# A change to a kernel

A Trainium2 kernel in raw Bass. Each change is traced through the code before it is run; then its result is given, and at the end why.

## The inputs

From the reference program:

~~~python
kernel_name = 'mk_decoder_preln_d1_seqx_r4_6ab490'
~~~

The reference program's inputs, by name, type and shape:

~~~text
x: float32 [8, 256, 512]
ctx_2048: float32 [8, 256, 512]
L0_attn_w_qkv: float32 [1536, 512]
L0_attn_w_out: float32 [512, 512]
L0_xattn_encoding: float32 [2, 1, 1, 512, 16]
L0_xattn_Wq: float32 [256, 256]
L0_xattn_bq: float32 [256]
L0_xattn_Wk: float32 [256, 256]
L0_xattn_bk: float32 [256]
L0_xattn_Wv: float32 [256, 256]
L0_xattn_bv: float32 [256]
L0_xattn_Wm: float32 [256, 256]
L0_xattn_bm: float32 [256]
L0_ffn_Wg: float32 [16, 512]
L0_ffn_W1: float32 [16, 352, 512]
L0_ffn_W3: float32 [16, 352, 512]
L0_ffn_W2: float32 [16, 512, 352]
L0_ffn_Ws1: float32 [704, 512]
L0_ffn_Ws3: float32 [704, 512]
L0_ffn_Ws2: float32 [512, 704]
~~~

## The kernel

This version passes the check below. Parts that the changes do not touch are left out, as marked.

~~~python
import numpy as np
import concourse.bass as bass
from concourse import mybir
from contextlib import ExitStack
P = 128
B, S, D = 8, 256, 512
T = B * S
NT = T // P
H = 16
G = 512
DC = D // P
HD = D // H
CH = S
CC = CH // P
XHD = CH // H
E, GR, EG = 16, 4, 4
# ... lines 17 to 19 left out
I = 352
IC = (I + P - 1) // P
IP = IC * P
I_ROWS = [min(P, I - c * P) for c in range(IC)]
EW = 2 * DC * I
WC = EW + IC * D
# ... lines 26 to 45 left out
AX = mybir.AxisListType
# ... lines 47 to 63 left out
def layer_norm(nc, name, x_sb, xn, ident, rows=None, source=None, before=lambda block: None, after=lambda block: None):
    with ExitStack() as ctx:
        sb = lambda n, s, d: ctx.enter_context(nc.sbuf_tensor(f"{name}_{n}", s, d))
        sem = lambda n: ctx.enter_context(nc.semaphore(f"{name}_{n}"))
# ... lines 68 to 72 left out
        pair = sb("pair", [P, 4, 2, D], F16)
# ... lines 74 to 87 left out
        def _(dve):
# ... lines 89 to 97 left out
            nc.vector.tensor_scalar(std[:, :], moments[:, :, 1], EPS, None, ALU.add).then_inc(moments_ready, 1)
# ... lines 99 to 105 left out
            def keep_rows(t):
                dve.wait_ge(low_ready, t + 1)
                nc.vector.tensor_copy(rows[:, t, :, :], pair[:, t % 4, :, :]).then_inc(row_kept, 1)
            normalise(0)
            normalise(1)
            for t in range(NT):
# ... lines 112 to 114 left out
                nc.vector.tensor_tensor(pair[:, t % 4, 1, :], norm[:, t % 4, :], pair[:, t % 4, 0, :],
                                        ALU.subtract).then_inc(low_ready, 1)
                if rows is not None and t:
                    keep_rows(t - 1)
            if rows is not None:
                keep_rows(NT - 1)
        @block.scalar
        def _(act):
# ... lines 123 to 129 left out
            for t in range(NT):
                act.wait_ge(norm_ready, t + 1)
                if t >= 4:
                    act.wait_ge(turn_ready, t - 3)
                    if rows is not None:
                        act.wait_ge(row_kept, t - 3)
                nc.scalar.activation(pair[:, t % 4, 0, :], norm[:, t % 4, :], ACT.Copy).then_inc(high_ready, 1)
# ... lines 137 to 141 left out
        def _(pe):
            for t in range(NT):
# ... lines 144 to 146 left out
                for h in range(2):
                    for c in range(DC):
                        last = nc.tensor.transpose(turned[:, t % 4, h, c, :],
                                                   pair[:, t % 4, h, c * P:(c + 1) * P], ident[:, :])
                last.then_inc(turn_ready, 1)
        after(block)
class WeightSplit:
# ... lines 154 to 167 left out
    def programs(self, block, jobs, arrived, done):
# ... lines 169 to 174 left out
        def _(act):
            for n, (_dram, raw, pair) in enumerate(jobs):
                act.wait_ge(loaded[n], arrived[n])
                nc.scalar.activation(pair[0], raw, ACT.Copy).then_inc(high_ready, 1)
        @block.gpsimd
        def _(pool):
            for n, (_dram, raw, pair) in enumerate(jobs):
                pool.wait_ge(high_ready, done + n + 1)
                nc.gpsimd.tensor_tensor(pair[1], raw, pair[0], ALU.subtract).then_inc(low_ready, 1)
def self_attention(nc, split, x_sb, ident, x_dram, wqkv_dram, wout_dram, slot_rows, slot_outs, cleared):
    SCALE = float(HD) ** -0.5
    with ExitStack() as ctx:
        sb = lambda n, s, d: ctx.enter_context(nc.sbuf_tensor(f"sa_{n}", s, d))
        pb = lambda n, s, d: ctx.enter_context(nc.psum_tensor(f"sa_{n}", s, d))
        sem = lambda n: ctx.enter_context(nc.semaphore(f"sa_{n}"))
# ... lines 190 to 206 left out
        qs = sb("qs", [P, H, G], F16)
        ks = sb("ks", [P, H, G], F16)
        v = sb("v", [P, 4, D], F32)
        ones = sb("ones", [P, HD], F32)
        mx = sb("mx", [P, 4, H], F32)
        nm = sb("nm", [P, 4, H], F16)
        nmf = sb("nmf", [P, 4, H], F32)
        mt = sb("mt", [H, G], F16)
        pt = sb("pt", [P, 4, 2, G], F32)
# ... lines 216 to 220 left out
        sc = pb("sc", [P, 4, G], F32)
# ... lines 222 to 225 left out
        spilled, stacked, maxed, score_done = sem("spilled"), sem("stacked"), sem("maxed"), sem("score_done")
        neg_ready, mt_done, mt_ready, row_loaded = sem("neg_ready"), sem("mt_done"), sem("mt_ready"), sem("row_loaded")
        st_done, exp_done, pv_done, norm_done = sem("st_done"), sem("exp_done"), sem("pv_done"), sem("norm_done")
        y_high, y_low, dve_chain = sem("y_high"), sem("y_low"), sem("dve_chain")
        UNITS, SCORES, PAIRS = 16, 24, 16
# ... lines 231 to 233 left out
        with nc.Block() as block:
# ... lines 235 to 252 left out
            def _(dve):
                nc.vector.memset(ks[PB:PR, :, :], 1.0).then_inc(made_f, 1)
        block = ctx.enter_context(nc.Block())
        @block.tensor
        def _(pe):
            with pe.Fori(0, T // G) as g:
# ... lines 259 to 268 left out
                for bb in range(2):
                    for hq in range(4):
                        for part in range(3):
                            if n >= 4:
                                pe.wait_ge(maxed, SCORES * g + n - 3)
                            bank = sc[:, n % 4, :]
# ... lines 275 to 279 left out
                            for k in range(heads):
                                h = 4 * hq + (2 * (part - 1) if part else 0) + k
                                last = nc.tensor.matmul(bank[:, k * keys:(k + 1) * keys],
                                                        qs[0:QB, h, q0:q0 + P],
                                                        ks[0:QB, h, bb * S:bb * S + keys],
                                                        start=False, stop=(k == heads - 1), skip_group_check=True)
                            last.then_inc(score_done, 1)
# ... lines 287 to 289 left out
                mtp = pv[0:H, 0:G // 2].bitcast(F16)
# ... lines 291 to 293 left out
                def transposed_scores(p):
                    hq, bb, jj = p // 4, p // 2 % 2, p % 2
                    if p >= 2:
                        pe.wait_ge(exp_done, PAIRS * g + p - 1)
                    for i in range(2):
                        h, bank = 4 * hq + 2 * jj + i, sc[:, 2 * (p % 2) + i, :]
                        k0 = bb * S
                        nc.tensor.matmul(bank[:, 0:3 * P], identb[:, :], maskt[:, :, :].rearrange("p a c -> p (a c)"),
                                         start=True, stop=False, skip_group_check=True)
                        nc.tensor.matmul(bank[:, 0:S], ks[0:PR, h, k0:k0 + P], qs[0:PR, h, k0:k0 + S],
                                         start=False, stop=False, skip_group_check=True)
                        last = nc.tensor.matmul(bank[:, S:S + P], ks[0:PR, h, k0 + P:k0 + S],
                                                qs[0:PR, h, k0 + P:k0 + S], start=False, stop=True,
                                                skip_group_check=True)
                    last.then_inc(st_done, 1)
                def values(qd):
                    hq, bb = qd // 2, qd % 2
                    pe.wait_ge(exp_done, PAIRS * g + 2 * qd + 2)
# ... lines 312 to 315 left out
                    for out, values_of in zip(weighed(hq), (True, False)):
                        for kt in range(2):
                            for j in range(4):
                                pr = pt[:, (2 * qd + j // 2) % 4, j % 2, :]
                                lhs = v[:, 2 * bb + kt, (4 * hq + j) * HD:(4 * hq + j + 1) * HD] if values_of \
                                    else ones[:, :]
                                cols = slice(bb * S, bb * S + S) if kt == 0 else slice(bb * S + P, bb * S + S)
                                last = nc.tensor.matmul(out[j * HD:(j + 1) * HD, cols], lhs,
                                                        pr[:, 0:S] if kt == 0 else pr[:, S:S + P],
                                                        start=(kt == 0), stop=(kt == 1), skip_group_check=True,
# ... lines 326 to 330 left out
                for qd in range(8):
                    for p in (2 * qd + 2, 2 * qd + 3):
                        if p < PAIRS:
                            transposed_scores(p)
                    values(qd)
# ... lines 336 to 339 left out
        def _(dve):
            dve.sem_inc(proj_free, 2)
            dve.sem_inc(norm_done, 1)
            with dve.Fori(0, T // G) as g:
# ... lines 344 to 352 left out
                for bb in range(2):
                    for hq in range(4):
                        for part in range(3):
                            dve.wait_ge(score_done, SCORES * g + n + 1)
                            if part == 0:
                                out, heads = mx[:, 2 * bb, 4 * hq:4 * hq + 4], 4
                            else:
                                h0 = 4 * hq + 2 * (part - 1)
                                out, heads = mx[:, 2 * bb + 1, h0:h0 + 2], 2
                            nc.vector.reduce_max(out, sc[:, n % 4, :].rearrange("p (h k) -> p h k", h=heads),
                                                 AX.X).then_inc(maxed, 1)
                            n += 1
                dve.wait_ge(maxed, SCORES * g + SCORES)
                link.then_wait(nc.vector.tensor_scalar(nmf[:, :, :], mx[:, :, :], -1.0, M_CLAMP, ALU.mult, ALU.min))
                nc.vector.tensor_scalar(nm[:, :, :], nmf[:, :, :], -M_CLAMP, None, ALU.max).then_inc(neg_ready, 1)
                for hq in range(4):
# ... lines 369 to 371 left out
                    values, sums = weighed(hq)
# ... lines 373 to 375 left out
                    nc.vector.tensor_tensor(yf[:, hq % 2, :], values, rden[:, :], ALU.mult).then_inc(norm_done, 1)
                for t in range(4):
                    dve.wait_ge(proj_done, UNITS * g + 12 + t + 1)
                    nc.vector.tensor_tensor(x_sb[:, 4 * g + t, :], proj[:, t % 2, :], x_sb[:, 4 * g + t, :],
                                            ALU.add).then_inc(proj_free, 1)
                assert link.n == DVE_LINKS
        @block.scalar
        def _(act):
            with act.Fori(0, T // G) as g:
# ... lines 385 to 388 left out
                nc.scalar.activation(mt[:, :], pv[0:H, 0:G // 2].bitcast(F16), ACT.Copy).then_inc(mt_ready, 1)
# ... lines 390 to 392 left out
                for p in range(PAIRS):
                    act.wait_ge(st_done, PAIRS * g + p + 1)
                    if p >= 4:
                        act.wait_ge(pv_done, 8 * g + p // 2 - 1)
                    nc.scalar.activation(pt[:, p % 4, :, 0:3 * P], sc[:, 2 * (p % 2):2 * (p % 2) + 2, 0:3 * P],
                                         ACT.Exp, scale=SCALE).then_inc(exp_done, 1)
# ... lines 399 to 410 left out
        def _(sp):
            with sp.Fori(0, T // G) as g:
                for side in range(2):
# ... lines 414 to 418 left out
                    tile, parts = (ks, (0, 1, 0)) if side else (qs, (0, 0, 1))
# ... lines 420 to 423 left out
                zero = lambda rows, z: sp.dma_start(
                    rows.rearrange("(a p) n -> p a n", p=P),
                    z.rearrange("p (o n) -> p o n", o=1).to_broadcast([P, rows.shape[0] // P, z.shape[1]])
# ... lines 427 to 432 left out
                sp.dma_start(qs[PB:PR, :, :], mt[:, :]).then_inc(row_loaded, 16)
def row_moments(nc, name, x_sb, mean, rstd, beside):
    with ExitStack() as ctx:
        sb = lambda n, s, d: ctx.enter_context(nc.sbuf_tensor(f"{name}_{n}", s, d))
        sem = lambda n: ctx.enter_context(nc.semaphore(f"{name}_{n}"))
# ... lines 438 to 444 left out
        def _(dve):
# ... lines 446 to 452 left out
            nc.vector.tensor_scalar(std[:, :], moments[:, :, 1], EPS, None, ALU.add).then_inc(moments_ready, 1)
            link(nc.vector.tensor_copy(mean[:, :], moments[:, :, 0]))
            dve.wait_ge(std_ready, 1)
            nc.vector.reciprocal(rstd[:, :], std[:, :])
        @block.scalar
        def _(act):
            act.wait_ge(moments_ready, 1)
            nc.scalar.activation(std[:, :], std[:, :], ACT.Sqrt).then_inc(std_ready, 1)
def cross_attention(nc, split, x_sb, ctx_dram, enc_dram, w_dram, b_dram, bv_dram, wm_dram, bm_dram, we_dram, we_pairs):
    SCALE = float(XHD) ** -0.5
    PAIRS, QUADS, GROUPS, SLOTS = H // 2, 16, 4, 3
# ... lines 464 to 471 stand in the diff
        for what, ahead, k in USERS:
            if 0 <= t + ahead < B:
                before[what, t + ahead, k] = len(before)
    with ExitStack() as ctx:
        sb = lambda n, s, d: ctx.enter_context(nc.sbuf_tensor(f"ca_{n}", s, d))
        pb = lambda n, s, d: ctx.enter_context(nc.psum_tensor(f"ca_{n}", s, d))
        sem = lambda n: ctx.enter_context(nc.semaphore(f"ca_{n}"))
# ... lines 479 to 499 left out
        bv = sb("bv", [P, H, XHD], F32)
# ... lines 501 to 504 left out
        qs = sb("qs", [P, SLOTS, PAIRS, G], F16)
        ks = sb("ks", [P, SLOTS, PAIRS, G], F16)
        va = sb("va", [P, 2, 4, H, 2 * XHD], F32)
        identh = sb("identh", [P, P], F16)
        mx = sb("mx", [P, GROUPS, 4, 4], F32)
# ... lines 510 to 512 left out
        pt = sb("pt", [P, 8, G], F32)
# ... lines 514 to 520 left out
        sc = pb("sc", [P, RING, G], F32)
        st = pb("st", [P, RING, G], F32)
# ... lines 523 to 528 left out
        spilled, stacked, maxed = sem("spilled"), sem("stacked"), sem("maxed")
        score_done, st_done = [sem(f"score_done{a}") for a in range(2)], [sem(f"st_done{a}") for a in range(2)]
        neg_ready = sem("neg_ready")
        row_loaded = [sem(f"row_loaded{g}") for g in range(GROUPS)]
        exp_done, pv_done, norm_done = sem("exp_done"), sem("pv_done"), sem("norm_done")
# ... lines 534 to 538 left out
        with nc.Block() as block:
# ... lines 540 to 558 left out
            def _(dve):
                one_pair = float(np.array([1, 1], np.float16).view(np.float32)[0])
                nc.vector.memset(ks[:, :, :, :].rearrange("p s h n -> p (s h n)").bitcast(F32), one_pair
# ... lines 562 to 565 left out
                nc.vector.tensor_scalar(sign[:, :], signi[:, :], 2.0, -1.0, ALU.mult, ALU.add).then_inc(made, 1)
# ... lines 567 to 574 left out
        def _(pe):
# ... lines 576 to 579 left out
            def project(u, e):
# ... lines 581 to 585 left out
                free("project", e, u)
# ... lines 587 to 589 left out
            def values(kt, c):
                free("values", c, kt)
                split_product(nc, proj[:, 0:CH], lambda a, k: cx[:, c % 2, a, k, kt * P:(kt + 1) * P],
                              lambda p, k: w[:, p, 2, k, :], CC).then_inc(filled, 1)
            def turn_maxima(g, c):
                pe.wait_ge(neg_ready, GROUPS * c + g + 1)
                free("maxima", c, g)
                mtp = proj[0:4, 0:G // 2].bitcast(F16)
                for t in range(4):
                    last = nc.tensor.transpose(mtp[:, t * P:(t + 1) * P], nm[:, g, t, :], identh[:, :])
                last.then_inc(filled, 1)
            def project_out(oc, b):
                pe.wait_ge(y_low, GROUPS * b + GROUPS)
# ... lines 603 to 628 stand in the diff
                    pe.wait_ge(emptied, before["values", b, 3] + 1)
                pe.wait_ge(exp_done, 4 * (QUADS * b + qd) + 4)
# ... lines 631 to 637 stand in the diff
                last.then_inc(pv_done, 1)
# ... lines 639 to 654 stand in the diff
                    if maxima and qd in (5, 9, 13):
                        turn_maxima(qd // 4 - 1, c)
                    if maxima and qd in (10, 11, 12, 14):
                        values((10, 11, 12, 14).index(qd), c)
                    if attend:
                        weigh_values(b, qd)
            turns(turn)
        @block.vector
        def _(dve):
# ... lines 664 to 668 left out
                normalise(j, 0)
            def swap(u, e):
                dve.wait_ge(emptied, before["project", e, u] + 1)
                if 4 * e + u >= 2:
                    dve.wait_ge(rotated, 4 * e + u - 1)
                nc.vector.memset(waited[:, u:u + 1], 0.0)
                nc.vector.stream_shuffle(rf[:, u % 2, :], tf[:, u, :], [i ^ 1 for i in range(32)]).then_inc(swapped, 1)
            def add(u, e):
# ... lines 677 to 685 stand in the diff
                return link(nc.vector.tensor_scalar(nmf[:, g, :, :], mx[:, g, :, :], -1.0, M_CLAMP, ALU.mult, ALU.min))
            def clamp(g, c, negated):
                dve.wait_ge(dve_chain, negated)
                nc.vector.tensor_scalar(nm[:, g, :, :], nmf[:, g, :, :], -M_CLAMP, None, ALU.max).then_inc(neg_ready, 1)
            def turn_weighed(hq, b):
                dve.wait_ge(pv_done, QUADS * b + 4 * hq + 4)
                nc.vector.transpose(turned[:, :, :].rearrange("p a b -> p (a b)"), pv[:, :]).then_inc(turned_out, 1)
            def invert(hq, b):
# ... lines 694 to 705 left out
            def keep_values(kt, c):
                dve.wait_ge(filled, before["values", c, kt] + 1)
                nc.vector.tensor_tensor(va[:, c % 2, kt, :, 0:XHD], proj[:, 0:CH].rearrange("p (h d) -> p h d", h=H),
                                        bv[:, :, :], ALU.add).then_inc(emptied, 1)
            def residual(oc, b):
                dve.wait_ge(filled, before["out", b, oc] + 1)
                nc.vector.scalar_tensor_tensor(x_sb[:, 2 * b + oc, :], proj[:, :], bm[:, oc:oc + 1],
                                               x_sb[:, 2 * b + oc, :], ALU.add, ALU.add).then_inc(emptied, 1)
            def turn(t, attend, maxima, projects, pairs, ends):
                b, c, e, f = t, t + 1, t + 2, t + 3
                for qd in range(QUADS):
                    g = qd // 4 - 1
                    weighed = qd % 4 == 0 and (attend if qd else ends)
                    grouped = qd % 4 == 0 and (maxima if qd else attend)
                    hq, of, to = (g, b, c) if qd else (3, b - 1, b)
                    if maxima:
                        maximum(c, qd, 0)
                    if weighed:
# ... lines 724 to 729 stand in the diff
                        keep_values((11, 12, 13, 15).index(qd), c)
                    if maxima:
                        maximum(c, qd, 1)
                    if grouped:
# ... lines 734 to 752 stand in the diff
                            normalise(j, f)
            turns(turn)
        @block.scalar
        def _(act):
            def split_piece(b, m):
                n = PIECES[m % NP][1]
                act.wait_ge(w_loaded[m % 3], 16 * (WP // 3 * b + m // 3 + 1))
                if WP // 2 * b + m // 2:
# ... lines 761 to 765 left out
            def c_high_part(f):
                act.wait_ge(c_loaded, 16 * f + 16)
                if f >= 2:
                    act.wait_ge(filled, before["values", f - 2, 3] + 1)
# ... lines 770 to 773 left out
            def out(u, e):
                act.wait_ge(filled, before["project", e, u] + 1)
# ... lines 776 to 778 left out
            def high_part(u, e):
                act.wait_ge(rotated, 4 * e + u + 1)
                if e:
                    act.wait_ge(spilled, 32 * (4 * (e - 1) + u + 1))
                nc.scalar.activation(qk[:, 0, u, :], tf[:, u, :], ACT.Copy).then_inc(high_ready, 1)
            def y_high_part(hq, b):
                act.wait_ge(norm_done, GROUPS * b + hq + 1)
                if b:
                    act.wait_ge(filled, before["out", b - 1, 1] + 1)
                nc.scalar.activation(yt[:, 0, hq, :], yf[:, hq % 2, :], ACT.Copy).then_inc(y_high, 1)
            def keep_maxima(g, c):
# ... lines 790 to 800 stand in the diff
                for qd in range(QUADS):
                    if attend:
                        exponent(b, qd, 0)
# ... lines 804 to 823 stand in the diff
                        split_piece(b, qd - FIRST_PIECE)
                if pairs:
                    c_high_part(f)
            turns(turn)
        @block.gpsimd
        def _(pool):
            def c_low_part(f):
                pool.wait_ge(c_high, f + 1)
# ... lines 832 to 839 left out
            def roll(u, e):
                pool.wait_ge(swapped, 4 * e + u + 1)
                nc.gpsimd.tensor_tensor(tf[:, u, :], tf[:, u, :], freq[:, 0, :], ALU.mult).then_inc(rolled, 1)
                nc.gpsimd.tensor_tensor(rf[:, u % 2, :], rf[:, u % 2, :], freq[:, 1, :], ALU.mult).then_inc(rolled, 1)
            def low_part(u, e):
                pool.wait_ge(high_ready, 4 * e + u + 1)
                nc.gpsimd.tensor_tensor(qk[:, 1, u, :], tf[:, u, :], qk[:, 0, u, :], ALU.subtract).then_inc(low_ready, 1)
            def y_low_part(hq, b):
                pool.wait_ge(y_high, GROUPS * b + hq + 1)
                nc.gpsimd.tensor_tensor(yt[:, 1, hq, :], yf[:, hq % 2, :], yt[:, 0, hq, :],
                                        ALU.subtract).then_inc(y_low, 1)
            def low_piece(b, m):
                n = PIECES[m % NP][1]
                pool.wait_ge(w_high, WP * b + m + 1)
                nc.gpsimd.tensor_tensor(wpair[:, m % 2, 1, 0:n], wraw[:, m % 3, 0:n], wpair[:, m % 2, 0, 0:n],
                                        ALU.subtract).then_inc(w_low, 1)
# ... lines 856 to 870 stand in the diff
                        low_piece(b, qd - FIRST_PIECE)
                if pairs:
                    c_low_part(f)
            turns(turn)
        @block.sync
        def _(sp):
            def load_context(f):
                sp.dma_start(rawc[:, :, :], ctx_dram[CC * f:CC * f + CC].rearrange("t p d -> p t d")
# ... lines 879 to 887 left out
            def spill(u, e):
                sp.wait_ge(low_ready, 4 * e + u + 1)
                if e:
                    sp.wait_ge(stacked, 16 * (12 * (e - 1) + 3 * u + 3))
                for part in range(2):
                    sp.dma_start(scratch[part, u], qk[:, part, u, :]).then_inc(spilled, 16)
            def stack(u, e):
                sp.wait_ge(spilled, 32 * (4 * e + u + 1))
                if e >= SLOTS and u == 0:
                    for a in range(2):
                        sp.wait_ge(st_done[a], 2 * QUADS * (e - SLOTS + 1))
                tile, parts = ((qs, (0, 0, 1)), (ks, (0, 1, 0)))[u // 2]
                for r, part in enumerate(parts):
                    low = 64 * (u % 2) + r * XHD
                    sp.dma_start(tile[low:low + XHD, e % SLOTS, :, :],
                                 scratch[part, u].rearrange("(h d) n -> d h n", d=XHD)).then_inc(stacked, 16)
            def load_rows(g, c):
                sp.wait_ge(emptied, before["maxima", c, g] + 1)
                for a in range(2):
                    sp.dma_start(qs[64 * a + ROWS:64 * a + ROWS + 1, c % SLOTS, 2 * g:2 * g + 2, :],
                                 mt[2 * a:2 * a + 2, g, :]).then_inc(row_loaded[g], 16)
            load_context(0)
            for m in range(3):
                load_piece(0, m)
            def turn(t, attend, maxima, projects, pairs, ends):
                b, c, e, f = t, t + 1, t + 2, t + 3
                for qd in range(QUADS):
# ... lines 915 to 928 stand in the diff
                        if WP * b + m + 3 < WP * B:
                            load_piece(b + (m + 3) // WP, (m + 3) % WP)
            turns(turn)
            for k in range(2):
                sp.wait_ge(w_stored[k], 16 * (WP // 2 * B))
class SharedExpert:
    ROUNDS = T // G
    HIDDEN = T // G * IC
    BY_POOL = 2 * IC
    def __init__(self, nc, ctx, name, expert, xn, we_dram, sems, turn, beside):
# ... lines 939 to 941 left out
        pb = lambda n, s, d: ctx.enter_context(nc.psum_tensor(f"{name}_{n}", s, d))
        pair = sb("pair", [P, 2, WC], F16)
        halves = [(0, EW), (EW, WC)]
        with nc.sbuf_tensor(f"{name}_raw", [P, WC], F32) as raw:
            beside([(we_dram[expert, :, a:b], raw[:, a:b], (pair[:, 0, a:b], pair[:, 1, a:b])) for a, b in halves])
        self.up = pair[:, :, 0:EW].rearrange("p h (c j i) -> p h c j i", c=DC, j=2)
        self.down = pair[:, :, EW:WC].rearrange("p h (c d) -> p h c d", c=IC)
# ... lines 949 to 972 left out
    def tensor(self, pe, between=lambda g: None):
# ... lines 974 to 976 left out
        def hidden(g):
            for c in range(IC):
                n, rows = g * IC + c, I_ROWS[c]
                pe.wait_ge(self.lin_done, self.units + n + 1)
                for j in range(2):
                    last = split_product(nc, self.ab[0:rows, n % 2, j, :],
                                         lambda a, d: self.up[:, a, d, j, c * P:c * P + rows],
# ... lines 984 to 998 left out
    def scalar(self, act):
        nc = self.nc
        for n in range(self.HIDDEN):
            g, c, rows, k = n // IC, n % IC, I_ROWS[n % IC], n % 2
# ... lines 1003 to 1005 left out
            nc.scalar.activation(self.gate[0:rows, k, :], self.ab[0:rows, k, 0, :], ACT.Silu)
            nc.scalar.activation(self.lin[0:rows, k, :], self.ab[0:rows, k, 1, :], ACT.Copy).then_inc(self.lin_done, 1)
# ... lines 1008 to 1010 left out
            nc.scalar.activation(self.ht[0:rows, g % 2, 0, c, :], self.hf[0:rows, k, :], ACT.Copy
                                 ).then_inc(self.h_high, 1)
    def product(self, engine, compute, n):
        rows, k = I_ROWS[n % IC], n % 2
# ... lines 1015 to 1017 left out
        compute.tensor_tensor(self.hf[0:rows, k, :], self.gate[0:rows, k, :], self.lin[0:rows, k, :],
                              ALU.mult).then_inc(self.pool_product if n < self.by_pool else self.dve_product, 1)
    def low_part(self, engine, compute, n):
        g, c, rows, k = n // IC, n % IC, I_ROWS[n % IC], n % 2
        engine.wait_ge(self.h_high, self.units + n + 1)
        compute.tensor_tensor(self.ht[0:rows, g % 2, 1, c, :], self.hf[0:rows, k, :],
                              self.ht[0:rows, g % 2, 0, c, :], ALU.subtract).then_inc(self.pool_low if n < self.by_pool else self.dve_low, 1)
    def add(self, dve, x_sb, tile):
        dve.wait_ge(self.y_done, self.tiles + tile + 1)
        self.nc.vector.tensor_tensor(x_sb[:, tile, :], self.yp[:, tile % 2, :], x_sb[:, tile, :],
                                     ALU.add).then_inc(self.added, 1)
def route_and_share(nc, split, sems, ident, x_sb, xn, rows, route, wg_dram, we_dram, slot_rows, cleared):
    with ExitStack() as ctx:
        sb = lambda n, s, d: ctx.enter_context(nc.sbuf_tensor(f"ro_{n}", s, d))
        pb = lambda n, s, d: ctx.enter_context(nc.psum_tensor(f"ro_{n}", s, d))
        sem = lambda n: ctx.enter_context(nc.semaphore(f"ro_{n}"))
# ... lines 1034 to 1036 left out
        normalise = lambda jobs: layer_norm(nc, "fx_ln", x_sb, xn, ident, rows=rows,
# ... lines 1038 to 1048 left out
        before = sb("before", [P, E, E], BF16)
# ... lines 1050 to 1057 left out
        ends = sb("ends", [P, E], F32)
# ... lines 1059 to 1072 left out
        def _(pool):
# ... lines 1074 to 1084 left out
            for n in range(shared.by_pool):
                shared.product(pool, nc.gpsimd, n)
                shared.low_part(pool, nc.gpsimd, n)
            pool.wait_ge(routed, 1)
            for t, k in sends:
                nc.gpsimd.indirect_dma_start(
                    out=slot_rows, out_offset=bass.IndirectOffsetOnAxis(ap=route["index"][:, t, k:k + 1], axis=0),
                    in_=rows[:, t, :, :].rearrange("p h d -> p (h d)"), in_offset=None).then_inc(sent, 16)
# ... lines 1093 to 1110 left out
        def _(dve):
# ... lines 1112 to 1115 left out
            step(nc.vector.reduce_max(col[:, :], logits[:, :, :], AX.X))
# ... lines 1117 to 1119 left out
            step(nc.vector.reduce_sum(col[:, :], s[:, :, :], AX.X))
            step(nc.vector.reciprocal(col[:, :], col[:, :]))
            step(nc.vector.tensor_tensor(s[:, :, :], s[:, :, :], bc, ALU.mult))
            step(nc.vector.reduce_max(gs[:, :, :], s[:, :, :].rearrange("p t (g e) -> p t g e", g=GR), AX.X))
            dve.wait_ge(made, 6)
            def ranks(v, n):
# ... lines 1126 to 1133 left out
                step(nc.vector.tensor_tensor(c4, c4, e4, ALU.add))
                step(nc.vector.reduce_sum(rank[:, :, 0:n], c4, AX.X))
# ... lines 1136 to 1140 left out
            step(nc.vector.tensor_scalar(gs[:, :, :], gs[:, :, :], -1.0, None, ALU.add))
            step(nc.vector.tensor_tensor(l4, l4, gb, ALU.add))
# ... lines 1143 to 1149 left out
            for t in range(NT):
                step(nc.vector.tensor_tensor(tile_base[:, t + 1, :], tile_base[:, t, :], totals[:, t, :], ALU.add))
            step(nc.vector.tensor_scalar(counts[:, :], tile_base[:, NT, :], float(P - 1), None, ALU.add))
# ... lines 1153 to 1155 left out
            step(nc.vector.tensor_tensor_scan(ends[:, :], ones[:, :], tiles[:, :], 0.0, ALU.mult, ALU.add))
            step(nc.vector.tensor_tensor(base[:, :], ends[:, :], tiles[:, :], ALU.subtract))
            step(nc.vector.tensor_scalar(base[:, :], base[:, :], float(P), 1.0, ALU.mult, ALU.add))
            step(nc.vector.tensor_tensor(slot1[:, :, :], places[:, 0, :, :], tile_base[:, 0:NT, :], ALU.add))
            step(nc.vector.tensor_tensor(slot1[:, :, :], slot1[:, :, :],
                                         base[:, :].rearrange("p (o e) -> p o e", o=1).to_broadcast([P, NT, E]), ALU.add))
# ... lines 1162 to 1165 left out
            step(nc.vector.tensor_scalar(route["index"][:, :, :], top[:, :, 0:TOPK], -1.0, None, ALU.add))
            nc.vector.memset(hit[:, :, :], 0.0).then_inc(routed, 1)
            for t in range(4):
                shared.add(dve, x_sb, t)
            dve.wait_ge(routed, 1)
            for k in range(TOPK):
# ... lines 1172 to 1174 left out
                step(nc.vector.reduce_sum(route["weight"][:, :, k], hit[:, :, :], AX.X))
            step(nc.vector.tensor_copy(route["ends"][:, :], ends[0:1, :]))
            step(nc.vector.tensor_tensor(
                passed[:, :, :], tile_no[:, :].rearrange("p (t o) -> p t o", o=1).to_broadcast([1, TILES, E]),
                ends[0:1, :].rearrange("p (o e) -> p o e", o=1).to_broadcast([1, TILES, E]), ALU.is_ge))
            step(nc.vector.reduce_sum(owner[:, :], passed[:, :, :], AX.X))
            step(nc.vector.tensor_scalar(owner[:, :], owner[:, :], float(E - 1), None, ALU.min))
            step(nc.vector.scalar_tensor_tensor(packed[:, 0:TILES - 2], owner[:, 2:TILES], float(OWNER),
                                                owner[:, 1:TILES - 1], ALU.mult, ALU.add))
            step(nc.vector.scalar_tensor_tensor(packed[:, 0:TILES - 2], packed[:, 0:TILES - 2], float(OWNER),
                                                owner[:, 0:TILES - 2], ALU.mult, ALU.add))
            step(nc.vector.tensor_copy(route["owners"][:, 0:TILES - 2], packed[:, 0:TILES - 2]))
            step(nc.vector.tensor_scalar(route["pairs"][:, :], ends[0:1, E - 1:E], 1.0, None, ALU.add))
            step(nc.vector.tensor_scalar(route["pairs"][:, :], route["pairs"][:, :], 1, None, ALU.arith_shift_right))
            for g in range(1, shared.ROUNDS):
                for n in range(g * IC + IC, min(g * IC + 2 * IC, shared.HIDDEN)):
                    shared.product(dve, nc.vector, n)
                    shared.low_part(dve, nc.vector, n)
                for t in range(4 * g, 4 * g + 4):
                    shared.add(dve, x_sb, t)
        @block.scalar
        def _(act):
            act.wait_ge(shifted, 1)
            nc.scalar.activation(s[:, :, :], lg[:, :, :], ACT.Exp).then_inc(exped, 1)
            shared.scalar(act)
def routed_experts(nc, ident, route, we_pairs, slot_rows, slot_outs, jobs):
    with ExitStack() as ctx:
        sb = lambda n, s, d: ctx.enter_context(nc.sbuf_tensor(f"re_{n}", s, d))
        pb = lambda n, s, d: ctx.enter_context(nc.psum_tensor(f"re_{n}", s, d))
        sem = lambda n: ctx.enter_context(nc.semaphore(f"re_{n}"))
# ... lines 1205 to 1226 left out
        def turns(engine):
            return engine.value_load(route["pairs"][0:1, 0:1], min_val=1, max_val=(TILES - 4) // 2)
        @block.sync
        def _(sp):
# ... lines 1231 to 1237 left out
            with sp.Fori(1, E // 2) as i:
                for k in range(2):
                    sp.wait_ge(w_loaded, 32 * i + 16 * k)
                    done = sp.value_load(route["ends"][0:1, bass.ds(2 * i + k - 2, 1)], min_val=0, max_val=TILES)
# ... lines 1242 to 1245 left out
        def _(pool):
            pool.wait_ge(jobs_loaded, 16 * len(jobs))
            for n, (_dram, raw, pair) in enumerate(jobs):
                nc.gpsimd.tensor_copy(pair[0], raw).then_inc(jobs_done, 1)
                pool.wait_ge(jobs_done, n + 1)
                nc.gpsimd.tensor_tensor(pair[1], raw, pair[0], ALU.subtract)
# ... lines 1252 to 1363 left out
def combine_and_share(nc, sems, x_sb, xn, route, we_dram, slot_outs, out_dram, routed):
    RING = 8
    with ExitStack() as ctx:
        sb = lambda n, s, d: ctx.enter_context(nc.sbuf_tensor(f"co_{n}", s, d))
        sem = lambda n: ctx.enter_context(nc.semaphore(f"co_{n}"))
        shared = SharedExpert(nc, ctx, "sh1", E + 1, xn, we_dram, sems, 1, routed)
        yg = sb("yg", [P, RING, D], F32)
        fetched = [sem(f"fetched{r}") for r in range(RING)]
# ... lines 1372 to 1375 left out
        def _(pool):
            for m, (t, k) in enumerate(fetches):
                if m >= RING:
                    pool.wait_ge(used, m - RING + 1)
                nc.gpsimd.indirect_dma_start(
                    out=yg[:, m % RING, :], out_offset=None, in_=slot_outs,
                    in_offset=bass.IndirectOffsetOnAxis(ap=route["index"][:, t, k:k + 1], axis=0)
                ).then_inc(fetched[m % RING], 16)
# ... lines 1384 to 1390 left out
        def _(dve):
            def combine(count):
                for m in order[:count]:
                    t, k = fetches[m]
                    dve.wait_ge(fetched[m % RING], 16 * (m // RING + 1))
                    nc.vector.scalar_tensor_tensor(x_sb[:, t, :], yg[:, m % RING, :], route["weight"][:, t, k:k + 1],
                                                   x_sb[:, t, :], ALU.mult, ALU.add).then_inc(used, 1)
                    dve.wait_ge(used, m + 1)
                del order[:count]
            order = list(range(len(fetches)))
            for g in range(shared.ROUNDS + 1):
                for n in range(g * IC, min(g * IC + IC, shared.HIDDEN)):
                    shared.product(dve, nc.vector, n)
                    combine(3)
                    shared.low_part(dve, nc.vector, n)
                    combine(3)
                if g >= 1:
                    for t in range(4 * g - 4, 4 * g):
                        dve.wait_ge(used, len(fetches) - len(order))
                        shared.add(dve, x_sb, t)
                        dve.wait_ge(shared.added, shared.tiles + t + 1)
            combine(len(order))
# ... lines 1413 to 1419 left out
def decoder_block(nc, a):
    with ExitStack() as ctx:
# ... lines 1422 to 1439 left out
        with ExitStack() as ffn:
# ... lines 1441 to 1443 left out
            route = {
                "index": sf("fx_index", [P, NT, TOPK], I32),
                "weight": sf("fx_weight", [P, NT, TOPK], F32),
                "owners": sf("fx_owners", [1, TILES], I32),
                "ends": sf("fx_ends", [1, E], I32),
                "pairs": sf("fx_pairs", [1, 1], I32),
            }
            with nc.sbuf_tensor("fx_rows", [P, NT, 2, D], F16) as rows:
                route_and_share(nc, split, sems, ident, x_sb, xn, rows, route, a["wg"], a["we"], slot_rows, cleared)
            combine_and_share(nc, sems, x_sb, xn, route, a["we"], slot_outs, a["out"],
                              lambda jobs: routed_experts(nc, ident, route, we_pairs, slot_rows, slot_outs, jobs))
def laid_out(inputs):
    get = lambda k: np.asarray(inputs[k])
    heads = lambda m: m.reshape(XHD, H, *m.shape[1:]).swapaxes(0, 1).reshape(CH, *m.shape[1:])
    pad = lambda m, axis: np.concatenate(
        [m, np.zeros([IP - I if n == axis else s for n, s in enumerate(m.shape)], m.dtype)], axis)
# ... lines 1460 to 1466 stand in the diff
    up = up.reshape(EA, 2, I, DC, P).transpose(0, 4, 3, 1, 2).reshape(EA, P, EW)
    w2s = get("L0_ffn_Ws2").T.reshape(SH, I, D)
    down = pad(np.concatenate([get("L0_ffn_W2").swapaxes(1, 2), w2s]), 1)
    down = down.reshape(EA, IC, P, D).transpose(0, 2, 1, 3).reshape(EA, P, IC * D)
    out = {
        "x": get("x").reshape(NT, P, D),
        "ctx": get("ctx_2048").reshape(NT, P, D),
        "wqkv": get("L0_attn_w_qkv").T,
# ... lines 1475 to 1496 left out
~~~

## The check

Each version is built for the chip and then run in the instruction-level simulator with its race detector on. The run must end, and the outputs must be finite and agree with the reference within bounds. A version can fail by a data race, a semaphore race, a deadlock, NaN or inf, wrong values, a read of memory that it has not written, or a refusal by the build. The simulator fills memory that was never written with NaN and refuses most reads of bytes that still belong to an earlier tile.

## Change 1, to the kernel above

~~~diff
--- before.py
+++ after.py
@@ -464,8 +464,8 @@
     RING, ROWS = 3, 3 * XHD
     FIRST_PIECE = 4
     WP = 2 * NP
-    USERS = (("project", 2, 0), ("maxima", 0, 3), ("project", 2, 1), ("out", -1, 0), ("out", -1, 1), ("maxima", 1, 0),
-             ("project", 2, 2), ("project", 2, 3), ("maxima", 1, 1), ("values", 1, 0), ("values", 1, 1),
+    USERS = (("project", 2, 0), ("project", 2, 1), ("out", -1, 0), ("out", -1, 1), ("maxima", 1, 0),
+             ("project", 2, 2), ("maxima", 0, 3), ("project", 2, 3), ("maxima", 1, 1), ("values", 1, 0), ("values", 1, 1),
              ("values", 1, 2), ("maxima", 1, 2), ("values", 1, 3))
     before = {}
     for t in range(-2, B + 1):
@@ -603,26 +603,25 @@
                 free("out", b, oc)
                 split_product(nc, proj[:, :], lambda a, k: wm[:, a, k, oc * P:(oc + 1) * P],
                               lambda p, k: yt[:, p, k, :], GROUPS).then_inc(filled, 1)
-            def scores(c, qd, jj):
-                n, pair, qt = 2 * (QUADS * c + qd) + jj, 2 * (qd // 4) + jj, qd % 4
-                if qd == 0 and jj == 0:
+            def score(c, qd, k):
+                m, pair, qt = 4 * (QUADS * c + qd) + k, 2 * (qd // 4) + k // 2, qd % 4
+                if qd == 0 and k == 0:
                     pe.wait_ge(stacked, 16 * 12 * (c + 1))
-                if n >= 1:
-                    pe.wait_ge(maxed, 2 * n - 1)
-                for a in range(2):
-                    rows = slice(64 * a, 64 * a + ROWS)
-                    nc.tensor.matmul(sc[:, (2 * n + a) % RING, :], qs[rows, c % SLOTS, pair, qt * P:(qt + 1) * P],
-                                     ks[rows, c % SLOTS, pair, :], start=True, stop=True).then_inc(score_done[a], 1)
-            def transposed_scores(b, qd, jj):
-                n, pair, kt = 2 * (QUADS * b + qd) + jj, 2 * (qd // 4) + jj, qd % 4
-                if kt == 0 and jj == 0:
+                if m >= RING:
+                    pe.wait_ge(maxed, m - RING + 1)
+                rows = slice(64 * (k % 2), 64 * (k % 2) + ROWS)
+                nc.tensor.matmul(sc[:, m % RING, :], qs[rows, c % SLOTS, pair, qt * P:(qt + 1) * P],
+                                 ks[rows, c % SLOTS, pair, :], start=True, stop=True).then_inc(score_done[k % 2], 1)
+            def transposed_score(b, qd, k):
+                m, pair, kt = 4 * (QUADS * b + qd) + k, 2 * (qd // 4) + k // 2, qd % 4
+                if kt == 0 and k == 0:
                     pe.wait_ge(row_loaded[qd // 4], 32 * (b + 1))
-                if n >= 1:
-                    pe.wait_ge(exp_done, 2 * n - 1)
-                for a in range(2):
-                    rows = slice(64 * a, 64 * a + ROWS + 1)
-                    nc.tensor.matmul(st[:, (2 * n + a) % RING, :], ks[rows, b % SLOTS, pair, kt * P:(kt + 1) * P],
-                                     qs[rows, b % SLOTS, pair, :], start=True, stop=True).then_inc(st_done[a], 1)
+                if m >= RING:
+                    pe.wait_ge(exp_done, m - RING + 1)
+                a = 1 - k % 2
+                rows = slice(64 * a, 64 * a + ROWS + 1)
+                nc.tensor.matmul(st[:, m % RING, :], ks[rows, b % SLOTS, pair, kt * P:(kt + 1) * P],
+                                 qs[rows, b % SLOTS, pair, :], start=True, stop=True).then_inc(st_done[a], 1)
             def weigh_values(b, qd):
                 hq, kt = qd // 4, qd % 4
                 if qd == 0:
@@ -631,7 +630,7 @@
                 if kt == 0 and GROUPS * b + hq:
                     pe.wait_ge(turned_out, GROUPS * b + hq)
                 for j in range(4):
-                    h = 2 * hq + j // 2 + PAIRS * (j % 2)
+                    h = 2 * hq + j // 2 + PAIRS * (1 - j % 2)
                     last = nc.tensor.matmul(pv[j * 32:(j + 1) * 32, :], va[:, b % 2, kt, h, :],
                                             pt[:, (4 * qd + j) % 8, :], start=(kt == 0),
                                             stop=(kt == 3), skip_group_check=True, tile_position=(0, j * 32))
@@ -639,16 +638,16 @@
             def turn(t, attend, maxima, projects, pairs, ends):
                 b, c, e = t, t + 1, t + 2
                 for qd in range(QUADS):
-                    for jj in range(2):
+                    for k in range(4):
                         if attend and qd + 1 < QUADS:
-                            transposed_scores(b, qd + 1, jj)
+                            transposed_score(b, qd + 1, k)
                         if maxima and qd + 1 == QUADS:
-                            transposed_scores(c, 0, jj)
+                            transposed_score(c, 0, k)
                         if maxima:
-                            scores(c, qd, jj)
+                            score(c, qd, k)
                     if projects and qd in (0, 2, 6, 8):
                         project((0, 2, 6, 8).index(qd), e)
-                    if attend and qd == 1:
+                    if attend and qd == 7:
                         turn_maxima(3, b)
                     if ends and qd in (3, 4):
                         project_out(qd - 3, b - 1)
@@ -677,9 +676,9 @@
                 dve.wait_ge(rolled, 2 * (4 * e + u) + 2)
                 nc.vector.tensor_tensor(tf[:, u, :], tf[:, u, :], rf[:, u % 2, :], ALU.add).then_inc(rotated, 1)
             def maximum(c, qd, k):
-                n, jj, a = 2 * (QUADS * c + qd) + k // 2, k // 2, k % 2
-                dve.wait_ge(score_done[a], n + 1)
-                nc.vector.reduce_max(mx[:, qd // 4, qd % 4, 2 * a + jj:2 * a + jj + 1], sc[:, (2 * n + a) % RING, :], AX.X
+                m, jj, a = 4 * (QUADS * c + qd) + k, k // 2, k % 2
+                dve.wait_ge(score_done[a], m // 2 + 1)
+                nc.vector.reduce_max(mx[:, qd // 4, qd % 4, 2 * a + jj:2 * a + jj + 1], sc[:, m % RING, :], AX.X
                                      ).then_inc(maxed, 1)
             def negate(g, c):
                 dve.wait_ge(maxed, 16 * (GROUPS * c + g + 1))
@@ -724,6 +723,8 @@
                         turn_weighed(hq, of)
                     if grouped:
                         negated = negate(hq, to)
+                    if projects and qd in (2, 4, 8, 10):
+                        swap((2, 4, 8, 10).index(qd), e)
                     if ends and qd in (4, 5):
                         residual(qd - 4, b - 1)
                     if maxima and qd in (11, 12, 13, 15):
@@ -734,19 +735,17 @@
                         clamp(hq, to, negated)
                     if weighed:
                         inverted = invert(hq, of)
-                    if projects and qd in (1, 3, 7, 9):
-                        swap((1, 3, 7, 9).index(qd), e)
                     if maxima:
                         maximum(c, qd, 2)
                     if weighed:
                         divided = divide(hq, of, inverted)
-                    if projects and qd in (2, 5, 8, 11):
-                        add((2, 5, 8, 11).index(qd), e)
+                    if projects and qd in (3, 6, 9, 11):
+                        add((3, 6, 9, 11).index(qd), e)
                     if maxima:
                         maximum(c, qd, 3)
                     if weighed:
                         turn_back(hq, of, divided)
-                    if pairs and qd == 10:
+                    if pairs and qd == 11:
                         if f >= 1:
                             dve.wait_ge(x_low, 2 * f)
                         for j in range(CC):
@@ -790,11 +789,11 @@
                 act.wait_ge(filled, before["maxima", c, g] + 1)
                 nc.scalar.activation(mt[:, g, :], proj[0:4, 0:G // 2].bitcast(F16), ACT.Copy).then_inc(emptied, 1)
             def exponent(b, qd, k):
-                n, a = 2 * (QUADS * b + qd) + k // 2, k % 2
-                act.wait_ge(st_done[a], n + 1)
+                m, a = 4 * (QUADS * b + qd) + k, 1 - k % 2
+                act.wait_ge(st_done[a], m // 2 + 1)
                 if QUADS * b + qd >= 2:
                     act.wait_ge(pv_done, QUADS * b + qd - 1)
-                nc.scalar.activation(pt[:, (4 * qd + k) % 8, :], st[:, (2 * n + a) % RING, :], ACT.Exp, scale=SCALE
+                nc.scalar.activation(pt[:, (4 * qd + k) % 8, :], st[:, m % RING, :], ACT.Exp, scale=SCALE
                                      ).then_inc(exp_done, 1)
             def turn(t, attend, maxima, projects, pairs, ends):
                 b, c, e, f = t, t + 1, t + 2, t + 3
@@ -804,20 +803,20 @@
                         exponent(b, qd, 1)
                     if projects and qd in (1, 3, 7, 9):
                         out((1, 3, 7, 9).index(qd), e)
-                    if attend and qd == 2:
+                    if attend and qd == 8:
                         keep_maxima(3, b)
                     if maxima and qd in (6, 10, 14):
                         keep_maxima(qd // 4 - 1, c)
                     if attend:
                         exponent(b, qd, 2)
                         exponent(b, qd, 3)
-                    if projects and qd in (3, 6, 9, 12):
-                        high_part(qd // 3 - 1, e)
-                    if ends and qd == 1:
+                    if projects and qd in (5, 7, 11, 12):
+                        high_part((5, 7, 11, 12).index(qd), e)
+                    if ends and qd == 2:
                         y_high_part(3, b - 1)
-                    if attend and qd in (5, 9, 13):
+                    if attend and qd in (6, 10, 14):
                         y_high_part(qd // 4 - 1, b)
-                    if pairs and qd == 11:
+                    if pairs and qd == 13:
                         for j in range(CC):
                             x_high_part(j, f)
                     if attend and qd >= FIRST_PIECE:
@@ -856,15 +855,15 @@
             def turn(t, attend, maxima, projects, pairs, ends):
                 b, e, f = t, t + 2, t + 3
                 for qd in range(QUADS):
-                    if projects and qd in (1, 3, 7, 9):
-                        roll((1, 3, 7, 9).index(qd), e)
-                    if projects and qd in (3, 6, 9, 12):
-                        low_part(qd // 3 - 1, e)
-                    if ends and qd == 1:
+                    if projects and qd in (2, 4, 8, 10):
+                        roll((2, 4, 8, 10).index(qd), e)
+                    if projects and qd in (5, 7, 11, 12):
+                        low_part((5, 7, 11, 12).index(qd), e)
+                    if ends and qd == 2:
                         y_low_part(3, b - 1)
-                    if attend and qd in (5, 9, 13):
+                    if attend and qd in (6, 10, 14):
                         y_low_part(qd // 4 - 1, b)
-                    if pairs and qd == 11:
+                    if pairs and qd == 13:
                         for j in range(CC):
                             x_low_part(j, f)
                     if attend and qd >= FIRST_PIECE:
@@ -915,14 +914,14 @@
                     if pairs and qd == 0:
                         sp.wait_ge(c_low, f)
                         load_context(f)
-                    if attend and qd == 2:
+                    if attend and qd == 8:
                         load_rows(3, b)
                     if maxima and qd in (6, 10, 14):
                         load_rows(qd // 4 - 1, c)
-                    if projects and qd in (4, 6, 10, 12):
-                        spill((4, 6, 10, 12).index(qd), e)
-                    if projects and qd in (5, 7, 11, 13):
-                        stack((5, 7, 11, 13).index(qd), e)
+                    if projects and qd in (6, 8, 12, 13):
+                        spill((6, 8, 12, 13).index(qd), e)
+                    if projects and qd in (7, 9, 13, 14):
+                        stack((7, 9, 13, 14).index(qd), e)
                     if attend and qd >= FIRST_PIECE:
                         m = qd - FIRST_PIECE
                         store_piece(b, m)
@@ -1460,7 +1459,7 @@
     wx = np.stack([heads(get(f"L0_xattn_W{s}")).T for s in "qkv"])
     bx = np.concatenate([heads(get(f"L0_xattn_b{s}")).reshape(CC, P) for s in "qk"]).T
     wm = np.zeros((4, P, CH), np.float32)
-    order = [2 * g + j // 2 + H // 2 * (j % 2) for g in range(4) for j in range(4)]
+    order = [2 * g + j // 2 + H // 2 * (1 - j % 2) for g in range(4) for j in range(4)]
     wm.reshape(4, 4, 2, XHD, CH)[:, :, 0] = heads(get("L0_xattn_Wm").T).reshape(H, XHD, CH)[order].reshape(4, 4, XHD, CH)
     both = lambda routed, shared: np.concatenate([routed, shared.reshape(SH, I, D)])
     up = np.stack([both(get(f"L0_ffn_W{n}"), get(f"L0_ffn_Ws{n}")) for n in (1, 3)], 1)
~~~

### Trace

1. The hunks, in order.
- USERS: reorders the fills of `proj`, so the counts on `filled`/`emptied`; ("maxima",0,3) moves to between projects 2 and 3.
- PE `score`/`transposed_score`: `sc` and `st` go through 3 banks one matmul at a time; they touch `maxed`, `exp_done`, `score_done`, `st_done`. The half for `st` becomes `1 - k % 2`.
- `weigh_values`: head index for `va`.
- PE `turn`: four interleaved steps; `turn_maxima(3, b)` at qd 7.
- DVE `maximum`: bank and count. DVE `turn`: swap at 2, 4, 8, 10; add at 3, 6, 9, 11; normalise at 11.
- ACT `exponent`: bank, half, count. ACT `turn`: keep_maxima(3) at 8, high_part at 5, 7, 11, 12, y_high at 2 and 6, 10, 14, x_high at 13.
- Pool: roll at 2, 4, 8, 10; low_part at 5, 7, 11, 12; y_low and x_low moved alike.
- SP: load_rows(3) at 8; spill at 6, 8, 12, 13; stack at 7, 9, 13, 14.
- Host: `order` for `wm`.

2. Does the PE fill `proj` in USERS order? PE positions: project 0 (qd 0), 1 (2), out 0 (3), out 1 (4), maxima 0 (5), project 2 (6), maxima 3 of b (7), project 3 (8), maxima 1 (9), values 0, 1, 2 (10, 11, 12), maxima 2 (13), values 3 (14). The new tuple lists exactly this.

3. Ring of `sc`. m=0, 1, 2 go to banks 0, 1, 2 with no wait. m=3 (bank 0) waits `maxed` >= 1, so maximum 0 is over. m=63 waits 61, so maximum 60, also on bank 0, is over. Matmuls m and m+3 come from opposite row halves and share a bank; the collision between row tiles is closed because the DVE read of m, itself after matmul m, lies between. `score_done[a]` for m=0, 1, 2, 3 needs 1, 1, 2, 2, which equals `m // 2 + 1` per parity.

4. Ring of `st`. m=3 waits `exp_done` >= 1. For k=0 the half is a=1, and the first increment of `st_done[1]` is this one; `m // 2 + 1` = 1. For k=1, a=0, also 1. For k=2, `st_done[1]` is 2. A batch adds 32 to each half, so the wait `2 * QUADS * (e - SLOTS + 1)` in `stack` still means the whole of batch e-3.

5. Do heads stay matched? `pt[(4 * qd + j) % 8]` now holds head pair + PAIRS*(1 - j%2), since rows 64a hold that half. `weigh_values` takes `va` for `PAIRS * (1 - j % 2)`, and `order` permutes `wm` the same way. The maxima columns `2 * a + jj` still go to row `64 * a + ROWS`, with a meaning the row half in both. Values agree.

6. Can the later maxima 3 starve the PE? transposed_score(b, 12, 0) is issued in qd 11 and needs `row_loaded[3]` >= 32(b+1). PE turns the maxima at qd 7, ACT keeps them at qd 8 after exponents (b, 8, 0..1), whose matmuls were issued at PE qd 7, and SP loads at qd 8. project 3 at PE qd 8 waits for that same keep. No cycle appears. `nm[:, 3]` is rewritten in the next turn's qd 0 only after maximum(c, 15, 3), whose matmul follows the transpose on the PE.

7. Project chain: PE 0, 2, 6, 8; ACT out 1, 3, 7, 9; DVE swap 2, 4, 8, 10; Pool roll 2, 4, 8, 10; DVE add 3, 6, 9, 11; ACT high 5, 7, 11, 12; Pool low the same; SP spill 6, 8, 12, 13. Each follows its producer. swap(2) waits `rotated` >= 4e+1, met by add(0) at qd 3. swap(3) at qd 10 waits for add(1) at qd 6.

8. SP order for batch e. Within a qd the spill `if` stands before the stack `if`. Old lists: spill 4, 6, 10, 12 and stack 5, 7, 11, 13, so the order is spill 0, stack 0, spill 1, stack 1, spill 2, stack 2, spill 3, stack 3. New lists: spill 6, 8, 12, 13 and stack 7, 9, 13, 14. At qd 13, `(6, 8, 12, 13).index(13)` is 3 and `(7, 9, 13, 14).index(13)` is 2. The order becomes spill 2, spill 3, stack 2, stack 3.

9. What does stack(2, e) wait for? `sp.wait_ge(spilled, 32 * (4 * e + u + 1))`, for e=0 the value 96. Spills 0 and 1 give 64, and stack(1) has waited for it. Spill 2 issues two DMAs of 16 each, spill 3 two more, all on `spilled`. When the wait for 96 runs, up to 64 increments are in flight. Partial counts from all four can bring 64 to 96 while `scratch[part, 2]` has not landed.

10. Is spill 2 known to be over before spill 3 is issued? spill(3, e) waits `low_ready` >= 4e+4 and, for e > 0, `stacked` for the earlier batch. `low_ready` comes from Pool after `high_ready`; high_part(3, e) waits `rotated` and, for e > 0, `spilled` >= 32*(4*(e-1)+4), which is 128e, an old batch. None of them depends on spill(2, e). The bodies of `store_piece` and `load_piece` are left out; their printed neighbours use `w_stored` and `w_loaded`.

11. Does queue order rescue it? The DMA page of the Trainium skill says completion is not FIFO per issuing engine, and that two DMAs in flight on one semaphore let a wait pass before the earlier has landed. The wait at 96 is thus one that different increments can meet. The consequence behind it is a stack(2) read of `scratch[part, 2]` beside the spill's write.

12. Were similar waits clean before? spill(u, e) waits for an intermediate `stacked`, but its `low_ready` descends from project(u, e), which the PE issues after `stacked` >= 192(c+1) with c = e-1. All earlier stacks are then over. The same path covers ACT's wait on `spilled`, since stack(3, e-1) had waited for the full count. No such path covers step 9.

13. Remaining moves. y_high_part(3, b-1) at qd 2 precedes project_out at 3. y_high_part(0, b) at qd 6 waits for out(b-1, 1), filled at PE qd 4. normalise at 11 precedes x_high and x_low at 13. The `turn_back` body that guards `yf` is left out.

14. Weighing. The rings, heads and `proj` order hold up. The fault is at SP qd 13 of every projecting turn: the wait on `spilled` in stack(2, e) can be satisfied by spill 3. It is structural, not dependent on data, and the ambiguous wait comes before the unordered read of `scratch`. The forecast is a semaphore race, with a data race on `scratch` as the runner-up.

Verdict before the run: it fails with a semaphore race (chance of passing: 9 in 100).

### Result

The version failed with a semaphore race.

~~~text
SemaphoreRace: SP (I-10131) waits for semaphore $158 ca_spilled >= 96, which can be met by SP (I-10125) (incremented it to 80), SP (I-10126) (incremented it to 96) and also by SP (I-10128) (incremented it to 112), SP (I-10129) (incremented it to 128): on hardware the wait may pass after either.
~~~

## Trying a fix

Steps 8 and 9 found it: SP's wait for `ca_spilled` >= 96 is stack(2, 0); I-10125 and I-10126 are spill 2, I-10128 and I-10129 spill 3. A repair must issue stack 2 before spill 3, so the two `if` blocks change places.

~~~diff
--- before.py
+++ after.py
@@ -919,8 +919,8 @@
                     if maxima and qd in (6, 10, 14):
                         load_rows(qd // 4 - 1, c)
+                    if projects and qd in (7, 9, 13, 14):
+                        stack((7, 9, 13, 14).index(qd), e)
                     if projects and qd in (6, 8, 12, 13):
                         spill((6, 8, 12, 13).index(qd), e)
-                    if projects and qd in (7, 9, 13, 14):
-                        stack((7, 9, 13, 14).index(qd), e)
                     if attend and qd >= FIRST_PIECE:
                         m = qd - FIRST_PIECE
~~~

At qd 13 SP now waits for spill 2 before it issues spill 3, so no increment of spill 3 can meet the wait at 96. The other positions are distinct and keep their alternation. The new wait depends only on spill 2, issued at qd 12, so no cycle appears. The remaining risk is a second fault in the moved `proj` fills or in guards left out. Chance of passing: 88 in 100.

The patched version passed the check.

The pass confirms that stack 2 ahead of spill 3 removes the ambiguous wait; the patched version was not run on a chip. It cures the fault and keeps every position of the change, but gives up issuing spill 3 before SP waits for spill 2. "A repair must issue stack 2 before spill 3" is too strong: a semaphore of its own for each `u` would also separate the counts.

## Why change 1 failed

The deciding rule is in the Trainium skill's DMA page: completion is not FIFO per issuing engine, and DMAs in flight on one semaphore can fill each other's count. A chip would be harmed too. An engine's increment lands after that engine's own earlier writes, but the engines finish independently. So the mixed case of step 9, partial counts from all four DMAs, is the one to fear: some engines can make up the count while another engine's share of `scratch[part, 2]` has not landed, and `stack` could then read it stale. In the original kernel the lists `(4, 6, 10, 12)` and `(5, 7, 11, 13)` were disjoint and kept each stack before the next spill.

The trace in hindsight. The forecast was right. Steps 8 and 9 decided it, and step 10 showed that no wait orders spill 3 behind spill 2. The result confirms the race of step 9. The data race on `scratch` named as runner-up would follow from the same early pass and was not reported. The patched version's pass leaves no simulator objection to the rings, heads and `proj` order of steps 2 to 6. Step 6 leaned on the left-out body of `free` for project 3, step 10 on the printed neighbours of `store_piece` and `load_piece`, and step 13 left `turn_back` open.

To carry over. When a schedule moves DMA issues that share one counting semaphore, list the issues on that semaphore and every engine's waits on it in program order. Check that each increment which an intermediate wait does not count is ordered after that wait, or after the increments that the wait counts. Look first at slots where two index lists now share a value.
